# Transformer layer with paged window attention and gathered per-sequence weights

A Trainium2 kernel in raw Bass, and a series of changes to it. Each change is traced through the code, then its result is given.

The kernel works on 64 sequences of 64 tokens as 32 pairs that fill 128 partitions, in two phases with hand-written semaphores. In the first phase PE applies a block-diagonal weight built by Pool in `bd`, transposes the result and projects it with three products of high and low halves into `bank[2]` and `bank[3]`. ScalarE empties those banks, DVE and Pool apply the rotary tables and the norm, and SP stores `X1`, `QT` and `KVR` to DRAM scratch, while DVE runs the block-table steps of `indices()` alongside. The second phase gathers old and new key and value rows by indirect DMA, runs masked softmax attention, and applies the output and gathered expert weights. Each buffer reused from pair to pair is guarded by counts per pair, such as `s_kve`, `s_ve`, `s_rope` and `s_kvo`, which the next writer or reader waits for.

## The inputs

The reference program's inputs, by name, type and shape:

~~~text
x: float32 [64, 64, 512]
itok_B_1_198: int32 [64]
itok_Bx257_0_4111: int32 [64, 257]
itok_B_37_3939: int32 [64]
itok_B_0_15: int32 [64]
itok_B_0_6: int32 [64]
L0_cond_weights: float32 [200, 64, 64]
L1_cond_Wq: float32 [512, 512]
L1_cond_Wk: float32 [256, 512]
L1_cond_Wv: float32 [256, 512]
L1_cond_Wo: float32 [512, 512]
L1_cond_q_norm_scale: float32 [64]
L1_cond_k_norm_scale: float32 [64]
L1_cond_k_blocks: float32 [4112, 4, 16, 64]
L1_cond_v_blocks: float32 [4112, 4, 16, 64]
L2_cond_W: float32 [16, 512, 512]
L2_cond_b: float32 [16, 512]
L3_cond_W: float32 [512, 512]
L3_cond_A: float32 [8, 16, 512]
L3_cond_Bm: float32 [8, 512, 16]
L3_cond_scalings: float32 [8]
~~~

## The kernel

This version passes the check below. Parts that the changes do not touch are left out, as marked.

~~~python
from contextlib import ExitStack
import concourse.bass as bass
from concourse import mybir
F32 = mybir.dt.float32
I32 = mybir.dt.int32
F32R = mybir.dt.float32r
ALU = mybir.AluOpType
ACT = mybir.ActivationFunctionType
AXX = mybir.AxisListType.X
NB, T, D = 64, 64, 512
PAIRS = NB // 2
P = 128
KC = D // P
H, G, HD = 8, 4, 64
GP = G // 2
BLOCK, NBLK, NPOOL = 16, 257, 4112
WINDOW = 256
SCALE = 256.0 ** -0.5
EPS = 1e-6
SLOTS = 21
SPAN = SLOTS * BLOCK
CH = SPAN // 3
NCH = 3
WSLOTS = 5
NW = NB * WSLOTS
SLOT_MAX = NBLK - SLOTS
A_MAX = (NBLK * BLOCK - T) - BLOCK * SLOT_MAX
MASKW = SPAN + A_MAX
BIG = float(1 << 17)
NEG = -1e30
KVW = 2 * G * HD
E, NA, RANK, S0 = 16, 8, 16, 200
N_CONST = 18
PI = 3.141592653589793
C1, C2 = 6.28125, 0.0019353071795864769
MAGIC = 12582912.0
class Pair:
    def __init__(self, i, par):
        self.i, self.par, self.n = i, par, i * 2 + par
    def move(self, by):
        return Pair(self.i + (self.par + by) // 2, (self.par + by) % 2)
def at(tile, per_tile, i):
    return tile * per_tile + (i + 1)
def wait(eng, sem, value):
    if isinstance(value, int) and value <= 0:
        return
    eng.wait_ge(sem, value)
def wait_all(eng, passed, *pairs):
    for sem, value in pairs:
        wait(eng, sem, value)
    eng.sem_inc(passed, 1)
def exact_products(mm, out, pairs, start, stop):
    todo = [(l, r) for lh, ll, rh, rl in pairs for l, r in ((lh, rh), (lh, rl), (ll, rh))]
    for i, (l, r) in enumerate(todo):
        last = mm(out, l, r, start=start and i == 0, stop=stop and i == len(todo) - 1)
    return last
def build(nc, t, out):
    ctx = ExitStack()
    with ctx:
        def sb(name, shape, dt=F32):
            return ctx.enter_context(nc.sbuf_tensor(name, shape, dt))
        def sem(name):
            return ctx.enter_context(nc.semaphore(name))
        bank = [ctx.enter_context(nc.psum_tensor(f"bank{i}", [P, 512], F32)) for i in range(8)]
        x1_d = nc.dram_tensor("x1_scratch", [PAIRS, P, D], F32).ap()
        qt_d = nc.dram_tensor("qt_scratch", [PAIRS, P, D], F32).ap()
        kv_d = nc.dram_tensor("kv_scratch", [NB * T, KVW], F32).ap()
        tab_d = nc.dram_tensor("tab_scratch", [NB, SLOTS], F32).ap()
        tabw_d = nc.dram_tensor("tabw_scratch", [NB, WSLOTS], F32).ap()
# ... lines 70 to 82 left out
        NWL = KC * D * 2 + KC * P + D
        wlh = sb("wlh", [P, NWL], F32R)
        wll = sb("wll", [P, NWL], F32R)
        def late(tile, which):
            a, n = {"wo": (0, D), "w3": (KC * D, D), "a": (2 * KC * D, P), "b": (2 * KC * D + KC * P, D)}[which]
            k = 1 if which == "b" else KC
            return tile[:, a:a + k * n].rearrange("p (k n) -> p k n", k=k)
# ... lines 90 to 137 left out
        with pa:
            def sa(name, shape, dt=F32):
                return pa.enter_context(nc.sbuf_tensor(name, shape, dt))
# ... lines 141 to 146 left out
            g0i = sa("g0i", [P, PAIRS], I32)
            bd = sa("bd", [P, P])
            X = sa("X", [P, D])
            X1 = sa("X1", [P, D])
            XTH = sa("XTH", [P, KC, P], F32R)
            XTL = sa("XTL", [P, KC, P], F32R)
            QK = sa("QK", [P, H + G, HD])
            SQ = sa("SQ", [P, H + G, HD])
            RT = sa("RT", [P, H + G, HD])
            SW = sa("SW", [P, H + G, HD])
            KVR = sa("KVR", [P, KVW])
            QR = sa("QR", [P, H, HD])
            QT = sa("QT", [P, 2, KC, T])
            ss = sa("ss", [P, H + G])
            var = sa("var", [P, H + G])
            sd = sa("sd", [P, H + G])
            ri = sa("ri", [P, H + G])
            tab1 = sa("tab1", [P, 2, PAIRS, HD])
            tab2 = sa("tab2", [P, 2, PAIRS, HD])
# ... lines 166 to 190 left out
            uc = sa("uc", [NB, WSLOTS, BLOCK])
            bco = sa("bco", [NB, 1], I32)
            bcf = sa("bcf", [NB, 1])
            mxi = sa("mxi", [NB, WSLOTS], I32)
            mxf = sa("mxf", [NB, WSLOTS])
            sl21 = sa("sl21", [NB, SLOTS])
            sl5 = sa("sl5", [NB, WSLOTS])
            tabi = sa("tabi", [NB, NBLK], I32)
            tabf = sa("tabf", [NB, NBLK])
            tab21 = sa("tab21", [NB, SLOTS])
            tab5 = sa("tab5", [NB, WSLOTS])
            twb = sa("twb", [NB, NW])
            trb = sa("trb", [NB, NB, SLOTS])
            flat = trig[0:NB, :, :, :].rearrange("p a b c -> p (a b c)")
            MR = NB * SLOTS
            mr = [flat[:, i * MR:(i + 1) * MR] for i in range(3)] + [wlr[0:NB, i * MR:(i + 1) * MR] for i in range(2)]
            later = wlr[0:NB, 2 * MR:2 * MR + WSLOTS * NW].rearrange("p (a b) -> p a b", a=WSLOTS)
            LATER_END = 2 * MR + WSLOTS * NW
            junk = wlr[0:NB, LATER_END:LATER_END + NBLK]
            ew = wlr[0:NB, LATER_END + NBLK:LATER_END + NBLK + NW]
            has, oldi, newi = (flat[:, 3 * MR + i * SPAN:3 * MR + (i + 1) * SPAN] for i in range(3))
            phys = sa("phys", [NB, SLOTS, BLOCK])
            idi = sa("idi", [2 * 32, NB], I32)
            idf = sa("idf", [2 * 32, NB])
            pe16i = sa("pe16i", [2 * 32, 1], I32)
            pe16 = sa("pe16", [2 * 32, 1])
            adi = sa("adi", [P, NB], I32)
            adf = sa("adf", [P, NB])
            pni = sa("pni", [P, 1], I32)
# ... lines 220 to 222 left out
            N_SMALL = 11
            block = pa.enter_context(nc.Block())
            def bodies(eng, body, between={}):
                cuts = sorted({1, PAIRS - 3, PAIRS - 2, PAIRS - 1, PAIRS} | set(between))
                begin = 0
                for cut in cuts:
                    if cut + 1 - begin <= 2:
                        for p in range(begin, cut + 1):
                            body(p)
                    else:
                        with eng.Fori(begin, cut + 1) as p:
                            body(p)
                    begin = cut + 1
                    if cut in between:
                        between[cut]()
            def has_pair(q):
                return not isinstance(q, int) or 0 <= q < PAIRS
            PREP = {}
            @block.vector
            def _(dve):
                n = [0]
                def step(ins, name=None):
                    n[0] += 1
                    ins.then_inc(s_prep, 1)
                    if name:
                        PREP[name] = n[0]
                    dve.wait_ge(s_prep, n[0])
# ... lines 250 to 252 left out
                step(v.tensor_copy(pmf[:, :], pm[:, :]))
                v.tensor_scalar(g0i[:, :], cb[:, :], float(T), pmf[:, 0:1], ALU.mult, ALU.add).then_inc(s_w0i, 1)
                dve.wait_ge(s_small, 16 * N_SMALL)
                step(v.tensor_scalar(pos[:, :], kvb[:, :], pmf[:, 0:1], None, ALU.add))
# ... lines 257 to 259 left out
                def each(ins_of):
                    for k, turn in both:
                        n[0] += 1
                        ins_of(k, turn).then_inc(s_prep, 1)
                    dve.wait_ge(s_prep, n[0])
# ... lines 265 to 269 left out
                each(lambda k, turn: v.tensor_scalar(tr[:, k], tr[:, k], -3.1415925, None, ALU.max))
                v.tensor_scalar(nsc[:, :, :], nsc[:, :, :], 1.0, None, ALU.add).then_inc(s_arg, 1)
                dve.wait_ge(s_arg, 1)
                step(v.tensor_scalar(nscn[:, :, :], nsc[:, :, :], -1.0, None, ALU.mult))
                def tables(a, b):
                    hh = HD // 2
                    for q in range(2):
                        def w(tile, c):
                            return tile[:, q, c:c + hh].unsqueeze(1).to_broadcast([P, b - a, hh])
                        v.tensor_tensor(tab1[:, q, a:b, 0:hh], trk[:, 1, a:b], w(nsc, 0), ALU.mult)
                        v.tensor_tensor(tab1[:, q, a:b, hh:HD], trk[:, 1, a:b], w(nsc, hh), ALU.mult)
                        v.tensor_tensor(tab2[:, q, a:b, 0:hh], trk[:, 0, a:b], w(nsc, 0), ALU.mult)
                        step(v.tensor_tensor(tab2[:, q, a:b, hh:HD], trk[:, 0, a:b], w(nscn, hh), ALU.mult))
                def indices():
                    dve.wait_ge(s_wq, KC)
                    for i_, f_, j_, g_ in ((kvi, kvf, ti, slot0), (kri, krf, kr2, kr3)):
                        step(v.tensor_copy(f_[:, :], i_[:, :]))
                        yield
                        step(v.tensor_scalar(j_[:, :], f_[:, :], float(1 - WINDOW), 0.0, ALU.add, ALU.max))
                        yield
                        step(v.tensor_scalar(j_[:, :], j_[:, :], 4, None, ALU.arith_shift_right))
                        yield
                        step(v.tensor_scalar(g_[:, :], j_[:, :], float(SLOT_MAX), None, ALU.min))
                        yield
# ... lines 294 to 324 left out
                    yield
                    step(v.tensor_copy(bcf[:, :], bco[:, :]))
                    yield
                    step(v.tensor_copy(mxf[:, :], mxi[:, :]))
                    yield
                    step(v.scalar_tensor_tensor(c80[:, :, :].rearrange("p a b -> p (a b)"), u80[:, :], bcf[:, 0:1],
                                                v80[:, :], ALU.add, ALU.mult))
                    yield
                    dve.wait_ge(s_tabin, 32)
                    for i in range(WSLOTS):
                        step(v.tensor_scalar(ew[:, :], twb[:, :], tab5[:, i:i + 1], None, ALU.is_equal))
                        yield
                        step(v.scalar_tensor_tensor(later[:, i, :], f257[:, :], mxf[:, i:i + 1], ew[:, :],
                                                    ALU.is_lt, ALU.mult), "later")
                        yield
                    for i in range(WSLOTS):
                        step(v.tensor_scalar(mr[i], trb[:, :, :].rearrange("p b s -> p (b s)"),
                                             tab5[:, i:i + 1], None, ALU.is_equal))
                        yield
# ... lines 344 to 379 left out
                    yield
                def first(q):
                    dve.wait_ge(s_xin, at(q, 16, 15))
                    dve.wait_ge(s_l0, at(q, 1, 0))
                    wait(dve, s_x1o, 16 * q)
                    wait(dve, s_xtp, q)
                    v.tensor_tensor(X1[:, :], bank[0][:, :], X[:, :], ALU.add).then_inc(s_x1, 1)
                def turned(q):
                    dve.wait_ge(s_xth, at(q, 1, 0))
                    v.tensor_tensor(XTL[:, :, :].rearrange("p a b -> p (a b)"), bank[1][:, :],
                                    XTH[:, :, :].rearrange("p a b -> p (a b)").bitcast(F32),
                                    ALU.subtract).then_inc(s_xt, 1)
                R = 5
                def rotated(p, a, b, q, which):
                    dst, tab = ((RT, tab1), (SW, tab2))[which - 1]
                    v.tensor_tensor(dst[:, a:b, :], QK[:, a:b, :],
                                    tab[:, q, bass.ds(p, 1), :].to_broadcast([P, b - a, HD]),
                                    ALU.mult).then_inc(s_rope, 1)
                def body(p):
                    if has_pair(p):
                        dve.wait_ge(s_qe, at(p, 1, 0))
                        wait(dve, s_sum, p)
                        rotated(p, 0, H, 0, 2)
                        wait(dve, s_qr, p)
                        rotated(p, 0, H, 0, 1)
                    if has_pair(p + 1):
                        turned(p + 1)
                    if not has_pair(p):
                        return
                    dve.wait_ge(s_kve, at(p, 1, 0))
                    rotated(p, H, H + G, 1, 1)
                    rotated(p, H, H + G, 1, 2)
                    v.tensor_reduce(ss[:, :], SQ[:, :, :], AXX, ALU.add).then_inc(s_rope, 1)
                    dve.wait_ge(s_rope, at(p, R, R - 1))
                    v.tensor_scalar(var[:, :], ss[:, :], 1.0 / HD, EPS, ALU.mult, ALU.add).then_inc(s_var, 1)
                    if has_pair(p + 2):
                        first(p + 2)
                    dve.wait_ge(s_sd, at(p, 1, 0))
                    v.reciprocal(ri[:, :], sd[:, :]).then_inc(s_ri, 1)
                def split(high, low, raw):
                    return v.tensor_tensor(low, raw, high.bitcast(F32), ALU.subtract)
                first(0)
                for k in range(KC):
                    dve.wait_ge(s_wqh, k + 1)
                    split(wqh[:, k, :], wql[:, k, :], wqkv[:, k, :]).then_inc(s_wq, 1)
                turned(0)
                first(1)
# ... lines 427 to 429 left out
                def go_on(n_steps):
                    def run():
                        for _ in range(n_steps):
                            next(work)
                    return run
                def late_low(i):
                    def run():
                        dve.wait_ge(s_wlh, i + 1)
                        part = slice(i * 1024, (i + 1) * 1024)
                        split(wlh[:, part], wll[:, part], wlr[:, part]).then_inc(s_wl, 1)
                        if i == 4:
                            dve.wait_ge(s_wlh, 6)
# ... lines 442 to 452 left out
            def _(sp):
# ... lines 454 to 468 left out
                ):
                    sp.dma_start(dst, src).then_inc(s_small, 16)
                for k in range(KC):
                    sp.dma_start(wqkv[:, k, :], t["wqkv"][k * P:(k + 1) * P, :]).then_inc(s_wqkv[k], 16)
# ... lines 473 to 475 left out
                sp.dma_start(x1_d[0], X1[:, :]).then_inc(s_x1o, 16)
                def body(p):
                    if has_pair(p + 1):
                        sp.wait_ge(s_x1, at(p + 1, 1, 0))
                        sp.dma_start(x1_d[bass.ds(p + 1, 1)], X1[:, :]).then_inc(s_x1o, 16)
                    if has_pair(p + 2):
                        sp.dma_start(X[:, :], x_v[bass.ds(p + 2, 1)]).then_inc(s_xin, 16)
                    if has_pair(p - 1):
                        sp.wait_ge(s_qr, at(p - 1, 1, 0))
                        sp.wait_ge(s_ve, at(p - 1, 1, 0))
                        sp.dma_start(kvd_v[bass.ds(p - 1, 1)], KVR[:, :]).then_inc(s_kvo, 16)
                        sp.wait_ge(s_qt, at(p - 1, 1, 0))
                        sp.dma_start(qt_d[bass.ds(p - 1, 1)],
                                     QT[:, :, :, :].rearrange("p b c t -> p (b c t)")).then_inc(s_qto, 16)
                def tables_round():
                    sp.wait_ge(s_prep, PREP["tables"])
                    sp.dma_start(tab_d, tab21[:, :]).then_inc(s_tabout, 16)
                    sp.dma_start(tabw_d, tab5[:, :]).then_inc(s_tabout, 16)
                    sp.wait_ge(s_tabout, 32)
# ... lines 495 to 498 left out
                def late_weights():
# ... lines 500 to 508 left out
                    ):
                        sp.dma_start(dst, src).then_inc(s_wlate, 16)
                bodies(sp, body, {13: tables_round, 23: late_weights})
                sp.wait_ge(s_x1o, 16 * PAIRS)
                sp.wait_ge(s_kvo, 16 * PAIRS)
                sp.wait_ge(s_qto, 16 * PAIRS)
            @block.gpsimd
            def _(pool):
                made = [0]
                def make(ins):
                    made[0] += 1
                    ins.then_inc(s_const, 1)
                    pool.wait_ge(s_const, made[0])
                for tile, step, base, up in ((pm[0:T, :], 0, 0, 1), (pm[T:P, :], 0, 0, 1), (i257[:, :], 1, 0, 0),
                                             (i80i[:, :], 1, 0, 0), (bco[:, :], 0, 1, T), (mxi[:, :], 1, 0, WSLOTS),
# ... lines 524 to 537 left out
                assert made[0] == N_CONST
                pool.wait_ge(s_w0i, 1)
                for q in range(PAIRS):
                    pool.indirect_dma_start(out=g0[:, q, :], out_offset=None, in_=t["w0"],
                                            in_offset=bass.IndirectOffsetOnAxis(ap=g0i[:, q:q + 1], axis=0)
                                            ).then_inc(s_g[q % 4], 16)
                def block_of(q):
                    for half in range(2):
                        rows = slice(half * T, (half + 1) * T)
                        if half == 0:
                            wait_all(pool, s_pass_pool, (s_l0, q))
                        else:
                            wait_all(pool, s_pass_pool, (s_bd, at(q, 2, 0)))
                        nc.gpsimd.tensor_copy(bd[rows, rows], g0[rows, bass.ds(q, 1), :].rearrange("p o c -> p (o c)")
                                              ).then_inc(s_bd, 1)
                for i in range(4):
                    pool.wait_ge(s_g[i], 16 * (PAIRS // 4))
                block_of(0)
                block_of(1)
                def body(p):
                    if has_pair(p + 2):
                        block_of(p + 2)
                    if not has_pair(p):
                        return
                    hh = HD // 2
                    g = nc.gpsimd
                    if has_pair(p + 2):
                        pool.wait_ge(s_bd, at(p + 2, 2, 1))
                    pool.wait_ge(s_rope, at(p, 5, 3))
                    g.tensor_tensor(RT[:, :, 0:hh], RT[:, :, 0:hh], SW[:, :, hh:HD], ALU.add).then_inc(s_rsum, 1)
                    pool.wait_ge(s_rsum, at(p, 1, 0))
                    g.tensor_tensor(RT[:, :, hh:HD], RT[:, :, hh:HD], SW[:, :, 0:hh], ALU.add).then_inc(s_sum, 1)
                    pool.wait_ge(s_sum, at(p, 1, 0))
                    pool.wait_ge(s_ri, at(p, 1, 0))
                    wait(pool, s_qtp, p)
                    wait(pool, s_kvo, 16 * p)
                    g.tensor_tensor(QR[:, :, :], RT[:, 0:H, :], ri[:, 0:H].unsqueeze(2).to_broadcast([P, H, HD]),
                                    ALU.mult)
                    g.tensor_tensor(KVR[:, 0:G * HD].rearrange("p (g d) -> p g d", g=G), RT[:, H:H + G, :],
                                    ri[:, H:H + G].unsqueeze(2).to_broadcast([P, G, HD]),
                                    ALU.mult).then_inc(s_qr, 1)
                bodies(pool, body)
            @block.scalar
            def _(act):
                def copy(dst, src):
                    return nc.scalar.activation(dst, src, ACT.Copy)
                def turned(q):
                    act.wait_ge(s_xtp, at(q, 1, 0))
                    wait(act, s_kvps, q)
                    copy(XTH[:, :, :].rearrange("p a b -> p (a b)"), bank[1][:, :]).then_inc(s_xth, 1)
                for k in range(KC):
                    act.wait_ge(s_wqkv[k], 16)
                    copy(wqh[:, k, :], wqkv[:, k, :]).then_inc(s_wqh, 1)
                turned(0)
                act.wait_ge(s_arg, 1)
                nc.scalar.activation(trk, tr, ACT.Sin).then_inc(s_sin, 1)
                def late_high(i):
                    def run():
                        act.wait_ge(s_wlate, 16 * 7)
                        part = slice(i * 1024, (i + 1) * 1024)
                        copy(wlh[:, part], wlr[:, part]).then_inc(s_wlh, 1)
                        if i == 4:
                            copy(bparts[:, :], b2r[:, :]).then_inc(s_wlh, 1)
                    return run
                def body(p):
                    if has_pair(p):
                        act.wait_ge(s_qps, at(p, 1, 0))
                        wait(act, s_rope, 5 * p)
                        bq = bank[2][:, :].rearrange("p (h d) -> p h d", h=H)
                        copy(QK[:, 0:H, :], bq)
                        nc.scalar.activation(SQ[:, 0:H, :], bq, ACT.Square).then_inc(s_qe, 1)
                        act.wait_ge(s_kvps, at(p, 1, 0))
                        bk = bank[3][:, 0:G * HD].rearrange("p (g d) -> p g d", g=G)
                        copy(QK[:, H:H + G, :], bk)
                        nc.scalar.activation(SQ[:, H:H + G, :], bk, ACT.Square).then_inc(s_kve, 1)
                    if has_pair(p + 1):
                        turned(p + 1)
                    if has_pair(p - 1):
                        wait(act, s_qto, 16 * (p - 1))
                        act.wait_ge(s_qtp, at(p - 1, 1, 0))
                        copy(QT[:, :, :, :].rearrange("p b c t -> p c b t"),
                             bank[4][:, :].rearrange("p (c b t) -> p c b t", c=KC, b=2)).then_inc(s_qt, 1)
                    if has_pair(p):
                        act.wait_ge(s_var, at(p, 1, 0))
                        nc.scalar.activation(sd[:, :], var[:, :], ACT.Sqrt).then_inc(s_sd, 1)
                        wait(act, s_kvo, 16 * p)
                        copy(KVR[:, G * HD:KVW], bank[3][:, G * HD:KVW]).then_inc(s_ve, 1)
                bodies(act, body, {p: late_high(i) for i, p in enumerate((25, 26, 27, 28, 29))})
            @block.tensor
            def _(pe):
                mm = nc.tensor.matmul
                def counts():
                    pe.wait_ge(s_prep, PREP["later"])
                    for i2 in range(WSLOTS):
                        for i in range(WSLOTS):
                            last = mm(bank[5][0:NB, i2 * BLOCK:(i2 + 1) * BLOCK],
                                      later[:, i, :].rearrange("p (b s) -> p b s", s=WSLOTS)[:, :, i2],
                                      v80[:, i * BLOCK:(i + 1) * BLOCK], start=(i == 0), stop=(i == WSLOTS - 1))
                    last.then_inc(s_cnt, 1)
                def writers():
                    pe.wait_ge(s_prep, PREP["uc"])
                    for m in range(SLOTS):
                        for i in range(WSLOTS):
                            last = mm(bank[6][0:NB, m * BLOCK:(m + 1) * BLOCK],
                                      mr[i].rearrange("p (b s) -> p b s", s=SLOTS)[:, :, m],
                                      uc[:, i, :], start=(i == 0), stop=(i == WSLOTS - 1))
                    last.then_inc(s_lw, 1)
                def turn_indices():
                    pe.wait_ge(s_prep, PREP["idx"])
                    for k, tile in enumerate((oldi, newi)):
                        for c in range(NCH):
                            a = (k * NCH + c) * NB
                            last = nc.tensor.transpose(bank[7][0:CH, a:a + NB], tile[:, c * CH:(c + 1) * CH],
                                                       ident[0:NB, 0:NB])
                    last.then_inc(s_idxT, 1)
                def l0(q):
                    pe.wait_ge(s_xin, at(q, 16, 15))
                    pe.wait_ge(s_bd, at(q, 2, 1))
                    wait(pe, s_x1, q)
                    mm(bank[0][:, :], bd[:, :], X[:, :], start=True, stop=True).then_inc(s_l0, 1)
                def xt(q):
                    pe.wait_ge(s_x1, at(q, 1, 0))
                    wait(pe, s_xt, q)
                    for k in range(KC):
                        last = nc.tensor.transpose(bank[1][:, k * P:(k + 1) * P], X1[:, k * P:(k + 1) * P],
                                                   ident[:, :])
                    last.then_inc(s_xtp, 1)
                def body(p):
                    if has_pair(p):
                        pe.wait_ge(s_xt, at(p, 1, 0))
                        wait(pe, s_qe, p)
                        exact_products(mm, bank[2][:, :], [(XTH[:, k, :], XTL[:, k, :], wqh[:, k, 0:512],
                                                            wql[:, k, 0:512]) for k in range(KC)],
                                       True, True).then_inc(s_qps, 1)
                        wait(pe, s_ve, p)
                        exact_products(mm, bank[3][:, :], [(XTH[:, k, :], XTL[:, k, :], wqh[:, k, 512:1024],
                                                            wql[:, k, 512:1024]) for k in range(KC)],
                                       True, True).then_inc(s_kvps, 1)
                    if has_pair(p + 1):
                        xt(p + 1)
                    if has_pair(p + 2):
                        l0(p + 2)
                    if has_pair(p - 1):
                        pe.wait_ge(s_qr, at(p - 1, 1, 0))
                        wait(pe, s_qt, p - 1)
                        for c in range(KC):
                            last = nc.tensor.transpose(bank[4][:, c * P:(c + 1) * P],
                                                       QR[:, 2 * c:2 * c + 2, :].rearrange("p a b -> p (a b)"),
                                                       ident[:, :])
                        last.then_inc(s_qtp, 1)
                pe.wait_ge(s_const, N_CONST)
                l0(0)
                xt(0)
                l0(1)
                pe.wait_ge(s_wq, KC)
                bodies(pe, body, {19: counts, 22: writers, 26: turn_indices})
        pb = ExitStack()
        with pb:
            def sbt(name, shape, dt=F32):
                return pb.enter_context(nc.sbuf_tensor(name, shape, dt))
            KV = [sbt(f"KV{i}", [CH, NCH, KVW]) for i in range(4)]
            idxs = [sbt(f"idxs{i}", [CH, 2 * NCH], I32) for i in range(4)]
            FM = [sbt(f"FM{i}", [P, SPAN]) for i in range(4)]
            QB = [sbt(f"QB{i}", [P, 2, KC, T]) for i in range(2)]
            KT = [sbt(f"KT{i}", [P, GP, SPAN]) for i in range(2)]
            SM = [sbt(f"SM{i}", [P, SPAN]) for i in range(2)]
            PR = [sbt(f"PR{i}", [P, SPAN]) for i in range(2)]
            PT = [sbt(f"PT{i}", [CH, NCH, P]) for i in range(2)]
            ON = [sbt(f"ON{i}", [P, G, HD]) for i in range(2)]
            OTH = sbt("OTH", [P, KC, 2, T], F32R)
            OTL = sbt("OTL", [P, KC, 2, T], F32R)
# ... lines 709 to 718 left out
            XO = sbt("XO", [P, D])
# ... lines 720 to 722 left out
            OHS = sbt("OHS", [2 * 32, 2, P], F32R)
            XAM = sbt("XAM", [P, 2, T])
            XAH = sbt("XAH", [P, P], F32R)
            XAL = sbt("XAL", [P, P], F32R)
# ... lines 727 to 770 left out
            def bodies(eng, body):
                for n in range(4):
                    body(Pair(n // 2, n % 2), True, n >= 1, n >= 2)
                with eng.Fori(2, PAIRS // 2 - 1) as i:
                    body(Pair(i, 0), True, True, True)
                    body(Pair(i, 1), True, True, True)
                for n in range(PAIRS - 2, PAIRS + 2):
                    body(Pair(n // 2, n % 2), n < PAIRS, n <= PAIRS, True)
            def last_pair(pr):
                return isinstance(pr.n, int) and pr.n == PAIRS - 1
            @block.gpsimd
            def _(pool):
                def body(pr, attention, dense, adapted):
                    if not attention:
                        return
                    p = pr.n
                    for b in range(2):
                        k = 2 * pr.par + b
                        used = 8 * (p - 2) + 4 * (b + 1)
                        n = p * 2 + b
                        m0 = pool.value_load(moff[0:1, bass.ds(n, 1)], min_val=0, max_val=A_MAX)
                        wait_all(pool, s_pass_pool, (s_new[k], 16 * NCH * pr.i))
                        nc.gpsimd.tensor_copy(idxs[k][:, :], idxT[:, :, bass.ds(n, 1)].rearrange("p a o -> p (a o)")
                                              ).then_inc(s_reg[k], 1)
                        wait_all(pool, s_pass_pool, (s_mx, used))
                        nc.gpsimd.tensor_copy(FM[k][:, :], mask[:, bass.ds(m0, SPAN)]).then_inc(s_reg[k], 1)
                        wait_all(pool, s_pass_pool, (s_pv, used), (s_reg[k], at(pr.i, 2, 0)))
                        for c in range(NCH):
                            pool.indirect_dma_start(
                                out=KV[k][:, c, :], out_offset=None, in_=t["pool"],
                                in_offset=bass.IndirectOffsetOnAxis(ap=idxs[k][:, c:c + 1], axis=0),
                                bounds_check=NPOOL * BLOCK - 1, oob_is_err=False).then_inc(s_old[k], 16)
                        wait_all(pool, s_pass_pool, (s_old[k], at(pr.i, 16 * NCH, 16 * NCH - 1)))
                        for c in range(NCH):
                            pool.indirect_dma_start(
                                out=KV[k][:, c, :], out_offset=None, in_=kv_d,
                                in_offset=bass.IndirectOffsetOnAxis(ap=idxs[k][:, NCH + c:NCH + c + 1], axis=0),
                                bounds_check=NB * T - 1, oob_is_err=False).then_inc(s_new[k], 16)
                bodies(pool, body)
            @block.sync
            def _(sp):
                def queries(pr):
                    wait(sp, s_s, 8 * (pr.n - 1))
                    sp.dma_start(QB[pr.par][:, :, :, :].rearrange("p b c t -> p (b c t)"),
                                 qt_d[bass.ds(pr.n, 1)]).then_inc(s_qin[pr.par], 16)
                def store(q):
                    sp.wait_ge(s_xo, at(q, 1, 0))
                    sp.dma_start(out_v[bass.ds(q, 1)], XO[:, :]).then_inc(s_ost, 16)
                queries(Pair(0, 0))
                def body(pr, attention, dense, adapted):
                    p = pr.n
                    def weights(b):
                        e = sp.value_load(eid[0:1, bass.ds(p * 2 + b, 1)], min_val=0, max_val=E - 1)
                        wait(sp, s_w2l[b], KC * p)
                        sp.dma_start(W2[b][:, :], w2_v[bass.ds(e, 1)]).then_inc(s_w2in[b], 16)
                    if attention:
                        weights(0)
                    if adapted:
                        store(p - 2)
                    if not attention:
                        return
                    wait(sp, s_x2, p)
                    sp.dma_start(XB1[:, :], x1_d[bass.ds(p, 1)]).then_inc(s_x1in, 16)
                    if not last_pair(pr):
                        queries(pr.move(1))
                    weights(1)
                bodies(sp, body)
                sp.wait_ge(s_ost, 16 * PAIRS)
            @block.scalar
            def _(act):
                def copy(dst, src):
                    return nc.scalar.activation(dst, src, ACT.Copy)
                def keys(pr, b, gp):
                    act.wait_ge(s_ktp, at(pr.n, 4, 2 * b + gp))
                    copy(KT[b][:, gp, :], bank[4][:, 0:SPAN]).then_inc(s_kt, 1)
                def exp(p, u):
                    act.wait_ge(s_m, at(p, 8, u))
                    wait(act, s_ptp, p * 8 + u - 1)
                    nc.scalar.activation(PR[u % 2][:, :], SM[u % 2][:, :], ACT.Exp, bias=nb[:, u:u + 1],
                                         scale=SCALE, accum_out=rs[:, u:u + 1]).then_inc(s_e, 1)
                def probs(p, u):
                    act.wait_ge(s_ptp, at(p, 8, u))
                    wait(act, s_pv, p * 8 + u - 1)
                    copy(PT[u % 2][:, :, :].rearrange("p c t -> p (c t)"),
                         bank[2 + u % 2][0:CH, 0:NCH * P]).then_inc(s_pt, 1)
                def heads(p, b):
                    act.wait_ge(s_otp, at(p, 2, b))
                    copy(OTH[:, :, b, :], bank[4][:, 0:256].rearrange("p (c t) -> p c t", c=KC)).then_inc(s_oth, 1)
                def high(q, b, k):
                    if k == 0:
                        act.wait_ge(s_w2in[b], at(q, 16, 15))
                        wait(act, s_l2, 2 * q - 1 + b)
                    part = slice(k * D, (k + 1) * D)
                    copy(W2H[b][:, part], W2[b][:, part]).then_inc(s_w2h[b], 1)
                def body(pr, attention, dense, adapted):
                    p, q, r = pr.n, pr.n - 1, pr.n - 2
                    if attention:
                        exp(p, 0)
                    if dense:
                        probs(q, 7)
                    if adapted:
                        act.wait_ge(s_x3p, at(r, 1, 0))
                        copy(XTH3[:, :, :].rearrange("p k t -> p (k t)"), bank[7][:, :]).then_inc(s_xt3h, 1)
                    if attention:
                        exp(p, 1)
                        probs(p, 0)
                        keys(pr, 1, 0)
                        exp(p, 2)
                        probs(p, 1)
                    if dense:
                        heads(q, 1)
                        high(q, 1, 0)
                    if attention:
                        exp(p, 3)
                        probs(p, 2)
                    if dense:
                        high(q, 1, 1)
                        high(q, 1, 2)
                    if attention:
                        keys(pr, 1, 1)
                        exp(p, 4)
                        probs(p, 3)
                    if dense:
                        act.wait_ge(s_x2p, at(q, 1, 0))
                        copy(XT2[:, :, :, 0, :], bank[7][:, :].rearrange("p (k b t) -> p k b t", b=2, t=T)
                             ).then_inc(s_xt2h, 1)
                    if attention:
                        exp(p, 5)
                        probs(p, 4)
                    if dense:
                        high(q, 1, 3)
                    if attention:
                        if not last_pair(pr):
                            keys(pr.move(1), 0, 0)
                        exp(p, 6)
                        probs(p, 5)
                        heads(p, 0)
                        for k in range(KC):
                            high(p, 0, k)
                        exp(p, 7)
                        probs(p, 6)
                        if not last_pair(pr):
                            keys(pr.move(1), 0, 1)
# ... lines 914 to 917 left out
            def _(dve):
                v = nc.vector
                v.memset(OHS[:, :, :].bitcast(F32), 0.0).then_inc(s_ohz, 1)
                dve.wait_ge(s_ohz, 1)
                def low(dst, exact, high):
                    return v.tensor_tensor(dst, exact, high.bitcast(F32), ALU.subtract)
                def masked(pr, u):
                    p, k = pr.n, 2 * pr.par + u // 4
                    wait_all(dve, s_pass_dve, (s_reg[k], at(pr.i, 2, 1)), (s_e, p * 8 + u - 1), (s_s, at(p, 8, u)))
                    v.tensor_tensor_reduce(out=SM[u % 2][:, :], in0=bank[u % 2][:, 0:SPAN], in1=FM[k][:, :],
                                           scale=1.0, scalar=-3e38, op0=ALU.add, op1=ALU.max,
                                           accum_out=mx[:, u:u + 1]).then_inc(s_mx, 1)
                    dve.wait_ge(s_mx, at(p, 8, u))
                    v.tensor_scalar(nb[:, u:u + 1], mx[:, u:u + 1], -SCALE, None, ALU.mult).then_inc(s_m, 1)
                def norm(p, b):
                    dve.wait_ge(s_e, at(p, 8, 4 * b + 3))
# ... lines 934 to 936 left out
                    v.tensor_tensor(ON[b][:, :, :], bank[5][:, 0:256].rearrange("p (g d) -> p g d", g=G),
                                    rinv[:, 4 * b:4 * b + 4].unsqueeze(2).to_broadcast([P, G, HD]),
                                    ALU.mult).then_inc(s_on, 1)
                def heads(p, b):
                    dve.wait_ge(s_oth, at(p, 2, b))
                    low(OTL[:, :, b, :], bank[4][:, 0:256].rearrange("p (c t) -> p c t", c=KC),
                        OTH[:, :, b, :]).then_inc(s_ot, 1)
                def lowest(q, b, k):
                    dve.wait_ge(s_w2h[b], at(q, KC, k))
                    part = slice(k * D, (k + 1) * D)
                    low(W2L[b][:, part], W2[b][:, part], W2H[b][:, part]).then_inc(s_w2l[b], 1)
                def x3(q, b):
                    rows = slice(b * T, (b + 1) * T)
                    dve.wait_ge(s_l2, at(q, 2, b))
                    v.tensor_tensor(XB3[rows, :], L2BANK[b][0:T, :], XB2[rows, :], ALU.add).then_inc(s_x3a, 1)
                    dve.wait_ge(s_x3a, at(q, 2, b))
                    v.tensor_tensor(XB3[rows, :], L2BANK[b][T:P, :], XB3[rows, :], ALU.add).then_inc(s_x3, 1)
# ... lines 954 to 1028 left out
                def turn_x(tile, s_done):
                    for k in range(KC):
                        last = nc.tensor.transpose(bank[7][:, k * P:(k + 1) * P], tile[:, k * P:(k + 1) * P],
                                                   ident[:, :])
                    last.then_inc(s_done, 1)
# ... lines 1034 to 1053 left out
                def turn(p, u):
                    pe.wait_ge(s_e, at(p, 8, u))
                    wait(pe, s_pt, p * 8 + u - 1)
                    for c in range(NCH):
                        last = nc.tensor.transpose(bank[2 + u % 2][0:CH, c * P:(c + 1) * P],
                                                   PR[u % 2][:, c * CH:(c + 1) * CH], ident[:, :])
                    last.then_inc(s_ptp, 1)
# ... lines 1061 to 1070 left out
                def heads(p, b):
                    pe.wait_ge(s_on, at(p, 2, b))
                    for gp in range(GP):
                        last = nc.tensor.transpose(bank[4][:, gp * P:(gp + 1) * P],
                                                   ON[b][:, 2 * gp:2 * gp + 2, :].rearrange("p g d -> p (g d)"),
                                                   ident[:, :])
                    last.then_inc(s_otp, 1)
                def output(q):
                    pe.wait_ge(s_ot, at(q, 2, 1))
                    wait(pe, s_xo, q)
                    tok = [x[:, :, :, :].rearrange("p c b t -> p c (b t)") for x in (OTH, OTL)]
                    exact_products(mm, bank[6][:, :], [(tok[0][:, c, :], tok[1][:, c, :], wo_h[:, c, :], wo_l[:, c, :])
                                                       for c in range(KC)], True, True).then_inc(s_o, 1)
# ... lines 1084 to 1094 left out
                def dense3(a, b, start):
                    exact_products(mm, bank[6][:, :], [(*x3t[k], w3_h[:, k, :], w3_l[:, k, :]) for k in range(a, b)],
                                   start, False)
# ... lines 1098 to 1178 left out
def kernel(**inputs):
# ... lines 1180 to 1188 left out
    def rows(pool):
        return pool.transpose(0, 2, 1, 3).reshape(NPOOL * BLOCK, G * HD)
# ... lines 1191 to 1215 left out
    t = {k: nc.dram_tensor(f"in_{k}", v.shape, mybir.dt.from_np(v.dtype), kind="ExternalInput").ap()
         for k, v in arrays.items()}
    out = nc.dram_tensor("out_dram", (NB * T, D), F32, kind="ExternalOutput").ap()
# ... lines 1219 to 1222 left out
~~~

## The check

Each version is built for the chip and then run in the instruction-level simulator with its race detector on. The run must end, and the outputs must be finite and agree with the reference within bounds. A version can fail by a data race (a PSUM bank conflict among them), a semaphore race, a deadlock, NaN or inf, wrong values, a read of memory that it has not written, or a refusal by the build. The simulator fills memory that was never written with NaN and refuses most reads of bytes that still belong to an earlier tile.

## Change 1, to the kernel above

~~~diff
--- before.py
+++ after.py
@@ -409,6 +409,7 @@
                     dve.wait_ge(s_kve, at(p, 1, 0))
                     rotated(p, H, H + G, 1, 1)
                     rotated(p, H, H + G, 1, 2)
+                    dve.wait_ge(s_kve, at(p, 1, 0))
                     v.tensor_reduce(ss[:, :], SQ[:, :, :], AXX, ALU.add).then_inc(s_rope, 1)
                     dve.wait_ge(s_rope, at(p, R, R - 1))
                     v.tensor_scalar(var[:, :], ss[:, :], 1.0 / HD, EPS, ALU.mult, ALU.add).then_inc(s_var, 1)
@@ -561,8 +562,6 @@
                         return
                     hh = HD // 2
                     g = nc.gpsimd
-                    if has_pair(p + 2):
-                        pool.wait_ge(s_bd, at(p + 2, 2, 1))
                     pool.wait_ge(s_rope, at(p, 5, 3))
                     g.tensor_tensor(RT[:, :, 0:hh], RT[:, :, 0:hh], SW[:, :, hh:HD], ALU.add).then_inc(s_rsum, 1)
                     pool.wait_ge(s_rsum, at(p, 1, 0))
~~~

The change adds a second DVE wait on `s_kve` before the `tensor_reduce` of `SQ`, and removes the Pool's wait on `s_bd` for pair `p + 2` ahead of the `RT` sums. Two things are to be checked: whether every later access to `bd` stays ordered after both halves of `block_of(p + 2)`, and whether the repeated `s_kve` wait asks only for a count already reached.

`block_of(p + 2)` writes `bd` in two halves, each ending in `.then_inc(s_bd, 1)`. PE reads `bd` in `l0(q)` after `pe.wait_ge(s_bd, at(q, 2, 1))`, a count of 2q + 2, and the next `block_of` waits for `s_l0`. Those accesses stay ordered. The added `s_kve` wait asks for p + 1, which the same queue passed two `rotated` calls earlier, so it holds too.

The removed line also separated two Pool instructions: half 1's `tensor_copy` on partitions 64 to 127, and the first `RT` sum on all 128. Half 1's own wait covers only half 0. What remains is `pool.wait_ge(s_rope, at(p, 5, 3))`, count 5p + 4, and DVE issues those four increments before `first(p + 2)`, so none depends on the copy.

The Trainium skill's GPSIMD page says that consecutive Pool instructions are no barrier between Q7 cores. It also says that core k serves partitions 16k to 16k + 15 of every instruction. Counted from each instruction's own first partition, the copy's first sixteen rows, partitions 64 to 79, go to core 0, while the sum gives those partitions to core 4. Two cores can read the same partitions of SBUF at once, which is a race.

Verdict: it fails with a data race.

Result: the version failed with a data race.

~~~text
RaceCondition: Serialization hazard (Pool instruction with Q7 core 0 reading SBUF partitions 64-79 then Pool instruction with Q7 core 4 reading SBUF partitions 64-79): the earlier instruction is Pool instruction #61 and engine Pool is only synchronized with Pool instructions through #60 when the current instruction issues; two Q7 cores both reading, or both writing, the same 16 SBUF partitions at the same time can corrupt data and hang the Pool engine (seen on trn2 hardware). Make the Pool engine wait for the earlier instruction's completion before it issues the current one.
Earlier instruction:
I-1277 :  PL TensorCopy out=[dt.float32@bd_set+8256:[[128, 64], [1, 64]]] in=[dt.float32@g0_set+131200:[[2048, 64], [1, 64]]]  update:S[w0_block_ready]++1
Current instruction:
[cut]
~~~

## Change 2, to the kernel above

~~~diff
--- before.py
+++ after.py
@@ -603,15 +603,19 @@
                     if has_pair(p):
                         act.wait_ge(s_qps, at(p, 1, 0))
                         wait(act, s_rope, 5 * p)
+                        wait(act, s_sum, p)
                         bq = bank[2][:, :].rearrange("p (h d) -> p h d", h=H)
                         copy(QK[:, 0:H, :], bq)
                         nc.scalar.activation(SQ[:, 0:H, :], bq, ACT.Square).then_inc(s_qe, 1)
+                    if has_pair(p + 1):
+                        turned(p + 1)
+                    if has_pair(p):
                         act.wait_ge(s_kvps, at(p, 1, 0))
+                        wait(act, s_kvo, 16 * p)
                         bk = bank[3][:, 0:G * HD].rearrange("p (g d) -> p g d", g=G)
                         copy(QK[:, H:H + G, :], bk)
-                        nc.scalar.activation(SQ[:, H:H + G, :], bk, ACT.Square).then_inc(s_kve, 1)
-                    if has_pair(p + 1):
-                        turned(p + 1)
+                        nc.scalar.activation(SQ[:, H:H + G, :], bk, ACT.Square)
+                        copy(KVR[:, G * HD:KVW], bank[3][:, G * HD:KVW]).then_inc(s_kve, 1)
                     if has_pair(p - 1):
                         wait(act, s_qto, 16 * (p - 1))
                         act.wait_ge(s_qtp, at(p - 1, 1, 0))
~~~

The scalar queue gains a wait on `s_sum`, runs `turned(p + 1)` before the key copies, and adds a `KVR` value copy that carries the `s_kve` increment. Two things are to be checked: whether the `s_sum`, `s_kvo` and `turned` waits can all be met in this order, and whether both value copies into `KVR` stay ordered against its store and the reuse of `bank[3]`.

For pair p the scalar queue waits for `s_sum` at p and `s_kvo` at 16p. Pool's second `RT` sum and SP's `KVR` store raise them for pair p - 1, and that store waits for `s_qr` and `s_ve` at p, both from work on pair p - 1. `turned(p + 1)` needs `s_kvps` at p + 1 and `s_xtp` at p + 2. PE reaches both after `s_xt` at p + 1, `s_qe` and `s_ve` at p, and `s_x1` at p + 2, all raised in bodies of earlier pairs or, for the first pair, ahead of the loop. None asks for `s_kve` at p + 1, and DVE too runs `turned(p + 1)` before its `s_kve` wait. All the waits can be met.

The first `KVR` copy carries `s_kve`. The second follows `s_var`, which DVE raises only after waiting for `s_kve`, so the two are ordered. SP stores after `s_ve`, PE refills `bank[3]` after `wait(pe, s_ve, p)`, and both copies of the next pair wait for `s_kvo`. The `Square` without an increment precedes the copy on ScalarE, whose queue the Trainium skill's PSUM page calls strict FIFO.

Verdict: it passes the check.

Result: the version passed the check.

## Change 3, to the kernel above

~~~diff
--- before.py
+++ after.py
@@ -281,7 +281,6 @@
                         v.tensor_tensor(tab2[:, q, a:b, 0:hh], trk[:, 0, a:b], w(nsc, 0), ALU.mult)
                         step(v.tensor_tensor(tab2[:, q, a:b, hh:HD], trk[:, 0, a:b], w(nscn, hh), ALU.mult))
                 def indices():
-                    dve.wait_ge(s_wq, KC)
                     for i_, f_, j_, g_ in ((kvi, kvf, ti, slot0), (kri, krf, kr2, kr3)):
                         step(v.tensor_copy(f_[:, :], i_[:, :]))
                         yield
~~~

The change removes the DVE's wait for `s_wq` to reach `KC` at the start of `indices()`. Two things are to be checked: whether everything `indices()` writes, including `junk`, `ew`, `later` and `mr` in `wlr`, is free of pending reads when written, and whether other waits still order those steps after the `split` calls that read `wqkv` and fill `wql`.

`s_wq` is raised by `split(...)` in the loop over `KC`, which is 512 // 128 = 4, and DVE itself issues these four. Each split first waits for `s_wqh` at k + 1, so ScalarE's copies out of `wqkv` have finished before the last split starts. The removed wait named only DVE's own instructions. The readers of the `wlr` slices have other guards: `counts` waits for `PREP["later"]`, `writers` for `PREP["uc"]`, and `late_high` for `s_wlate`. No reader loses its ordering.

`indices()` is a generator, advanced by `next(work)` in `go_on`, which stands below the split loop. Its steps therefore sit behind all four splits on the DVE queue, and the Trainium skill's PSUM page calls that queue strict FIFO. Each `step` also ends in `dve.wait_ge(s_prep, n[0])`. The first loop alone issues 2 x 4 = 8 such steps, so instructions newer than the splits have completed before any later step writes `junk`, `ew`, `later` or `mr`. PE, which reads `wql`, keeps `pe.wait_ge(s_wq, KC)`.

Verdict: it passes the check.

Result: the version passed the check.
